# A change to a kernel

A Trainium2 kernel in raw Bass. Each change is traced through the code before it is run; then its result is given, and at the end why.

## The inputs

The reference program's inputs, by name, type and shape:

~~~text
x: float32 [12500, 256]
src: int32 [200000]
dst: int32 [200000]
edge_weight1: float32 [200000, 1]
L0_gnn_Wq: float32 [256, 256]
L0_gnn_Wk: float32 [256, 256]
L0_gnn_Wv: float32 [256, 256]
L0_gnn_Wp: float32 [256, 256]
L0_gnn_bp: float32 [256]
L0_gnn_ln1_g: float32 [256]
L0_gnn_ln1_b: float32 [256]
L0_gnn_ln2_g: float32 [256]
L0_gnn_ln2_b: float32 [256]
L0_gnn_W1: float32 [256, 1024]
L0_gnn_b1: float32 [1024]
L0_gnn_W2: float32 [1024, 256]
L0_gnn_b2: float32 [256]
L1_gnn_W_lin: float32 [256, 256]
L1_gnn_b_lin: float32 [256]
L1_gnn_W_gat: float32 [256, 256]
L1_gnn_attn_l: float32 [8, 32]
L1_gnn_attn_r: float32 [8, 32]
L1_gnn_gat_bias: float32 [256]
~~~

## The kernel

This version passes the check below. Parts that the changes do not touch are left out, as marked.

~~~python
from contextlib import ExitStack
import concourse.bass as bass
from concourse import mybir
F32 = mybir.dt.float32
I32 = mybir.dt.int32
ALU = mybir.AluOpType
ACT = mybir.ActivationFunctionType
AXX = mybir.AxisListType.X
P = 128
N, D, H, E = 12500, 256, 8, 200000
HD = D // H
FFN = 4 * D
# ... lines 13 to 16 left out
NSPAN = -(-E // SPAN)
ST = 8
CH = 2 * ST
RW = CH + 1
# ... lines 21 to 28 left out
BIG = 1.0e30
# ... lines 30 to 37 left out
class Chain:
    def __init__(self, eng, sem, per):
        self.eng, self.sem, self.per, self.k, self.n = eng, sem, per, 0, 0
    def start(self, n):
        self.k, self.n = 0, n
    def did(self, ins):
        ins.then_inc(self.sem, 1)
        self.k += 1
    def sync(self):
        self.eng.wait_ge(self.sem, self.n * self.per + self.k)
    def seq(self, ins):
        self.did(ins)
        self.sync()
    def end(self):
        assert self.k == self.per, (self.k, self.per)
class Blk:
    def __init__(self, n, layer):
        self.n, self.layer, self.c = n, layer, n + layer * NB
        self.par, self.tri, self.half = n % 2, n % 3, n // 2
        self.live = 0 <= n < NB
# ... lines 58 to 84 left out
def build(nc, x, last, edges, span_src, Wq, Wk, Wv, Wp, bp, g1, b1n, g2, b2n, W1, b1, W2, b2,
          Wl, bl, Wg, al, ar, gb, out):
    ctx = ExitStack()
    with ctx:
        def sb(name, shape, dt=F32):
            return ctx.enter_context(nc.sbuf_tensor(name, shape, dt))
# ... lines 91 to 102 left out
        ident = sb("ident", [P, P])
        ones = sb("ones", [P, P])
# ... lines 105 to 126 left out
        qs = sb("qs", [P, ST, D])
        erq = sb("erq", [P, ST, H])
        oh = sb("oh", [P, 3, CH, P])
        oht = sb("oht", [P, 2, 4, P])
        oh0 = sb("oh0", [P, 2, 2])
        prod = sb("prod", [P, 2, 2, D])
        absd = sb("absd", [P, 2, 4, P])
        ev = sb("ev", [P, 4, 2, HV])
        acc = sb("acc", [P, 2, ST, HV])
# ... lines 136 to 154 stand in the diff
        bank = [ctx.enter_context(nc.psum_tensor(f"bank{i}", [P, 512], F32)) for i in range(8)]
        used = [0]
        def carve(n):
            a = used[0]
            used[0] += n
            assert used[0] <= GW
            return Gf[:, a:a + n]
        st = sb("st", [P, 4, 6])
        mv = sb("mv", [P, 4, 2])
# ... lines 164 to 206 left out
        cmpe = [ev[:, :, :, :].rearrange("p a k n -> p (a k n)")[:, c * NT:(c + 1) * NT] for c in range(LC)]
        S_ = {}
        for name in """const_made gather_free stats_made setup_loaded path_dve path_pe w_loaded
            q_x0 q_x1 q_x2 q_x3 q_dve q_rstd q_relu q_tr q_hT q_mm q_ka q_st0 q_st1 q_st2 q_st3 q_vq
            rec_ld rec_f slots sel_made x_mm x_cp fields mask_made er_made tables span_rdy rows_rdy
            m_w m_wge m_acc m_h m_x m_dve0 m_dve1 m_dve2 m_var1 m_var2 m_var3 m_rs1 m_rs2 m_rs3
            m_tr0 m_tr1 m_tr2 m_cp0 m_cp1 m_cp2 m_mm0 m_mm1 m_mm2 m_w1 m_gelu f_tr f_cp f_mm f_w
            m_sxm m_sh2 m_sft m_rdacc m_fo m_xmb f_neg0 f_lin m_xb m_hb m_h1b f_in0 f_in1 f_in2 f_in3 f_in4 f_in5 f_max f_rec f_att f_bias f_pos f_neg f_out f_st0 f_st1 f_st2""".split():
            S_[name] = sem(name)
# ... lines 216 to 222 stand in the diff
        gat = [[sem(f"gat{p}_{s}") for s in range(ST)] for p in range(2)]
        def gathered(layer, m):
            return 32 * (m // (2 * ST) + 1 + layer * len(range(m % (2 * ST), NSPAN, 2 * ST)))
        def ohs_made(B, s):
# ... lines 227 to 233 stand in the diff
        def hc(ap):
            return ap.rearrange("p (h c) -> p h c", h=H)
        def hv(ap):
            return ap.rearrange("p (h w) -> p h w", h=H)
        @block.sync
        def _(sp):
            sp.dma_start(last_i[:, :], last.rearrange("(p c) -> p c", c=LC)).then_inc(S_["setup_loaded"], 16)
            sp.dma_start(last_row, last.rearrange("(o n) -> o n", o=1)).then_inc(S_["setup_loaded"], 16)
            for w, src in ((w_v, Wv), (w_kq[:, :, 0:D], Wk), (w_kq[:, :, D:2 * D], Wq)):
# ... lines 243 to 280 left out
            def spans_of(layer, b):
                base = layer * (NSPAN + 1)
                return nc.values_load_multi_w_load_instructions(
                    ready_rows[layer][:, b * ST:(b + 1) * ST], engines=[mybir.EngineType.SP], min_val=base + 1,
                    max_val=base + NSPAN + 1)[1]
# ... lines 286 to 288 left out
            def q_phase():
# ... lines 290 to 298 left out
                for par in range(2):
                    sp.wait_ge(acs[0][par], 32 * (NB // 2))
# ... lines 301 to 331 left out
            def dst_rows(B, s, n):
                p, r = step_at(B, s - ST)
                if p.live:
# ... lines 335 to 351 left out
            for par in range(2):
                sp.wait_ge(acs[1][par], 32 * (NB // 2))
# ... lines 354 to 358 left out
                sp.dma_start(fin_xm[k], xm_tab[bass.ds(t * P, P), :]).then_inc(S_[f"f_in{k}"], 16)
                sp.dma_start(fin_h[k], h2t_tab[bass.ds(t * P, P), :]).then_inc(S_[f"f_in{k}"], 16)
            for t in range(NT):
                f_load(t)
            for k in range(3):
                sp.wait_ge(S_[f"f_st{k}"], 16 * len(range(k, NT, 3)))
        @block.gpsimd
        def _(pool):
            cm = S_["const_made"]
# ... lines 368 to 374 stand in the diff
                      allow_small_or_imprecise_dtypes=True).then_inc(cm, 1)
            pool.iota(steps[:, :], [[1, NS]], base=0, channel_multiplier=0,
                      allow_small_or_imprecise_dtypes=True).then_inc(cm, 1)
            pool.iota(spanid[:, :], [[1, LC]], base=0, channel_multiplier=LC,
                      allow_small_or_imprecise_dtypes=True).then_inc(cm, 1)
            pool.iota(span_row[:, :], [[P, LC]], base=0, channel_multiplier=1,
                      allow_small_or_imprecise_dtypes=True).then_inc(cm, 1)
            def rstd(k, ready, n, done):
# ... lines 383 to 389 stand in the diff
                tab = (kv_tab, ft_tab)[layer]
                for m in range(NSPAN + LAND[layer]):
                    if m < NSPAN:
                        old = m - SLOTS[layer]
                        if old >= 0:
                            if old % ST == 0:
                                free = nc.values_load_multi_w_load_instructions(
                                    free_row[0:1, old:min(old + ST, NSPAN)], engines=[mybir.EngineType.Pool],
                                    min_val=layer * NS + 1, max_val=layer * NS + NS)[1]
                            pool.wait_ge(E_["ev_made"], free[old % ST])
# ... lines 400 to 420 left out
            def m_turn(t):
                if on(2, t):
                    pool.wait_ge(S_["m_dve1"], M1 * (t - 2) + M1)
                    wait(pool, S_["m_dve2"], M2 * (t - 3) + 1)
                    pool.tensor_tensor(h1b, h1, v_b2, ALU.add).then_inc(S_["m_h1b"], 1)
# ... lines 426 to 428 left out
                if on(2, t):
                    pool.wait_ge(S_["m_x"], 16 * (t - 1))
                    wait(pool, S_["m_dve2"], M2 * (t - 3) + 5)
                    pool.tensor_tensor(xb, xt, v_b2n, ALU.add).then_inc(S_["m_xb"], 1)
                if on(0, t):
                    pool.wait_ge(S_["m_h"], 16 * (t + 1))
                    wait(pool, S_["m_dve1"], M1 * (t - 1) + 1)
                    pool.tensor_tensor(hb, ht, v_bp, ALU.add).then_inc(S_["m_hb"], 1)
                if on(3, t):
                    pool.wait_ge(S_["m_dve2"], M2 * (t - 3) + 5)
                    wait(pool, S_["m_sxm"], 16 * (t - 3))
                    pool.tensor_tensor(xmb, xm, v_blr, ALU.add).then_inc(S_["m_xmb"], 1)
            m_turns(pool, m_turn)
            pool.wait_ge(S_["m_sxm"], 16 * NT)
            pool.wait_ge(S_["m_sh2"], 16 * NT)
            pool.wait_ge(S_["m_sft"], 16 * NT)
            pool.wait_ge(S_["tables"], 9)
            gathers(1)
            for t in range(NT):
                pool.wait_ge(S_["f_att"], t + 1)
                wait(pool, S_["f_neg"], t - 2)
                pool.tensor_tensor(fin_b[t % 3], fin_a[t % 3], v_gb, ALU.add).then_inc(S_["f_bias"], 1)
        @block.scalar
# ... lines 452 to 458 stand in the diff
                    act.wait_ge(S_["q_dve"], QN * (t + 1))
                    wait(act, S_[f"q_st{a}"], 48 * laps[0])
                    act.activation(hts[a], qns[a], ACT.Relu).then_inc(S_["q_relu"], 1)
                if not isinstance(t, int) or 1 <= t <= NT:
                    act.wait_ge(S_["q_tr"], t)
                    wait(act, S_["q_mm"], t - 4)
                    copy(hTs[b], bank[b % 2][:, 0:D], S_["q_hT"])
                if not isinstance(t, int) or t >= 2:
                    act.wait_ge(S_["q_mm"], t - 1)
                    wait(act, S_[f"q_st{c}"], 48 * laps[2])
                    copy(kvos[c][:, 0:D], bank[2 + c % 2][:, 0:D], S_["q_ka"])
                    act.activation(qos[c], bank[2 + c % 2][:, D:2 * D], ACT.Copy,
                                   scale=float(HD) ** -0.5).then_inc(S_["q_ka"], 1)
                if isinstance(t, int) and t < 6:
                    step_records(t)
            def step_records(e):
                o = (dsts, prevs, bms)[e // 2]
# ... lines 476 to 481 stand in the diff
            tiles(act, q_turn)
            def distances(B, g):
                for k in range(4):
                    act.activation(absd[:, g % 2, k, :], lane[:, :], ACT.Abs, scale=-1.0,
                                   bias=dloc[:, B.n, 4 * g + k:4 * g + k + 1]).then_inc(E_["ohd"], 1)
            def onehots(B, g):
                act.wait_ge(E_["ohd"], 16 * B.c + 4 * g + 4)
                act.activation(oh[:, B.tri, 4 * g:4 * g + 4, :].rearrange("p c n -> p (c n)"),
                               absd[:, g % 2, :, :].rearrange("p c n -> p (c n)"), ACT.Relu, scale=-1.0,
                               bias=ones[:, 0:1]).then_inc(E_["oh_made"], 1)
            def turned(B, g):
                act.wait_ge(E_["oht_tr"], B.c * 4 + g + 1)
                if g == 2:
                    act.wait_ge(E_["oh0_made"], 2 * B.c + 2)
                copy(oht[:, g % 2, :, :].rearrange("p c n -> p (c n)"), bank[0][:, :], E_["oht_cp"])
            def first_node(B):
                act.wait_ge(E_["oht_cp"], ohs_made(B, 0) if B.layer else B.c * 4 + 1)
                copy(oh0[:, B.par, 0:1], oht[:, 0, 0, 0:1], E_["oh0_made"])
                act.activation(oh0[:, B.par, 1:2], oht[:, 0, 0, 0:1], ACT.Identity, scale=-1.0,
                               bias=ones[:, 0:1]).then_inc(E_["oh0_made"], 1)
            def link_rows(B):
# ... lines 503 to 532 stand in the diff
                act.wait_ge(E_["dmade"], B.c + 1)
                act.activation(ex[:, B.par, :], df[:, :], ACT.Exp).then_inc(E_["ex_made"], 1)
            def sum_store(layer, B, h):
                act.wait_ge(E_["accd"], B.c * ST + 4 * h + 4)
                r = (2 * B.n + h) * 4 * P
                act.dma_start(sums[r:r + 4 * P, :].rearrange("(p j) w -> p j w", j=4),
                              acc[:, B.par, 4 * h:4 * h + 4, :]).then_inc(acs[layer][B.par], 16)
            def er_rows(B, s):
                v = act.value_load(tile_row[0:1, bass.ds(B.n * ST + s, 1)], min_val=0, max_val=NT - 1)
                act.wait_ge(E_["qexp"], (B.c - 1) * ST + s + 1)
                copy(erq[:, s, :], er_all[:, bass.ds(v * H, H)], S_["er_made"])
            def edge_phase(layer):
                def turn(B):
                    A = B.on(-1)
# ... lines 547 to 555 stand in the diff
                        if s == 6 and B.live:
                            links(B)
                            if B.on(1).live:
                                first_node(B.on(1))
                        if s % 2 == 0:
                            C, r = step_at(B, s + 4)
                            if C.live and layer == 0:
                                turned(C, r // 2)
                            C, r = step_at(B, s + 6)
                            if C.live:
                                distances(C, r // 2)
                        else:
                            C, r = step_at(B, s + 5)
                            if C.live:
                                onehots(C, r // 2)
                        C, r = step_at(B, s - 15)
                        if C.live and r % 4 == 3:
                            sum_store(layer, C, r // 4)
                        if layer == 1:
                            C, r = step_at(B, s + 4)
                            if C.live:
                                er_rows(C, r)
                        if s == 1 and A.live:
                            entering(A)
                            carried(A)
                        if s == 3 and A.live:
                            weights(A)
# ... lines 583 to 597 left out
            def m_turn(t):
                if on(2, t):
                    act.wait_ge(S_["m_tr1"], t - 1)
                    copy(h1T, bank[4][:, 0:D], S_["m_cp1"])
# ... lines 602 to 608 left out
                if on(0, t):
                    act.wait_ge(S_["m_tr0"], t + 1)
                    copy(atT, bank[4][:, 0:D], S_["m_cp0"])
                if on(3, t):
# ... lines 613 to 616 left out
                    act.activation(h2T, bank[5][:, 0:D], ACT.Relu).then_inc(S_["m_cp2"], 1)
                if isinstance(t, int) and t == 0:
                    folded()
            def folded():
                for c in range(2):
                    act.activation(blr[:, c * P:(c + 1) * P], ones[:, :], ACT.Copy,
                                   scale=v_bl[:, c:c + 1]).then_inc(S_["f_cp"], 1)
                act.wait_ge(S_["f_tr"], 1)
                copy(w_lt, bank[6][:, :], S_["f_cp"])
                act.wait_ge(S_["f_mm"], 1)
                for b, w in ((5, w_lge[:, 0, :]), (7, w_lge[:, 1, :]), (3, v_lge)):
                    copy(w, bank[b][:, 0:D + 2 * H], S_["f_w"])
            m_turns(act, m_turn)
            edge_phase(1)
            act.activation(neg, ident[:, :], ACT.Copy, scale=-1.0).then_inc(S_["f_neg0"], 1)
            for t in range(NT + 3):
                if t < NT:
# ... lines 634 to 636 left out
                    act.activation(fin_p[t % 3], fin_b[t % 3], ACT.Relu).then_inc(S_["f_pos"], 1)
                    act.activation(fin_n[t % 3], fin_b[t % 3], ACT.Relu, scale=-0.01).then_inc(S_["f_neg"], 1)
                if t >= 3:
                    u = t - 3
                    rows = min(P, N - u * P)
                    act.wait_ge(S_["f_out"], u + 1)
                    act.dma_start(out[u * P:u * P + rows, :], fin_o[u % 3][0:rows, :]).then_inc(S_[f"f_st{u % 3}"], 16)
        @block.tensor
        def _(pe):
            def mm(o, a, r, first=True, end=True):
# ... lines 647 to 653 stand in the diff
                for k in range(2):
                    mm(bank[4 + k][:, 0:half], ones[:, :], cmp_[c][:, k * half:(k + 1) * half],
                       c == 0, c == LC - 1)
                m = mm(bank[6][:, 0:NT], ones[:, :], cmpe[c], c == 0, c == LC - 1)
            m.then_inc(S_["path_pe"], 1)
            pe.wait_ge(S_["w_loaded"], 48)
            def q_turn(t, slots, laps):
                _, b, c = slots
                if not isinstance(t, int) or 1 <= t <= NT:
                    pe.wait_ge(S_["q_relu"], t)
                    wait(pe, S_["q_hT"], t - 2)
                    tr(bank[b % 2][:, 0:P], hts[b][:, 0:P])
                    tr(bank[b % 2][:, P:D], hts[b][:, P:D]).then_inc(S_["q_tr"], 1)
                if not isinstance(t, int) or t >= 2:
# ... lines 668 to 670 left out
                    for k in range(2):
                        mm(bank[2 + c % 2][:, :], hTs[c][:, k * P:(k + 1) * P], w_kq[:, k, :], k == 0, k == 1)
                    for k in range(2):
                        m = mm(bank[4 + c % 2][:, 0:D], hTs[c][:, k * P:(k + 1) * P], w_v[:, k, :], k == 0, k == 1)
# ... lines 675 to 677 left out
            def step_records(e):
# ... lines 679 to 682 left out
                for j in range(LC):
                    w = min(P, NS - j * P)
                    o = bank[6 + j // 4][:, j % 4 * P:j % 4 * P + w]
                    if j:
                        mm(o, rec[:, j - 1, e * P:(e + 1) * P], sel[:, j - 1, P:P + w], True, False)
                    m = mm(o, rec[:, j, e * P:(e + 1) * P], sel[:, j, 0:w], j == 0, True)
                m.then_inc(S_["x_mm"], 1)
            tiles(pe, q_turn)
            def turns(B, g):
                pe.wait_ge(E_["oh_made"], B.c * 4 + g + 1)
                wait(pe, E_["oht_cp"], B.c * 4 + g)
                for k in range(4):
                    m = tr(bank[0][:, k * P:(k + 1) * P], oh[:, B.tri, 4 * g + k, :])
                m.then_inc(E_["oht_tr"], 1)
            def spread(layer, B, s):
# ... lines 698 to 710 left out
                for k in range(2):
                    if layer == 0:
                        m = mm(bank[2 + s % 2][:, k * D:(k + 1) * D], oht[:, (s // 2) % 2, 2 * (s % 2) + k, :], qs[:, s, :])
                    else:
                        m = mm(bank[2 + s % 2][:, k * H:(k + 1) * H], ohs[s][:, k * P:(k + 1) * P], erq[:, s, :])
                m.then_inc(E_["qexp"], 1)
            def agg(B, s):
                pe.wait_ge(E_["ev_made"], B.c * ST + s + 1)
                o = sums_bank(B, s)
                mm(o, oh[:, B.tri, 2 * s, :], ev[:, s % 4, 0, :], True, False)
                mm(o, oh[:, B.tri, 2 * s + 1, :], ev[:, s % 4, 1, :], False, True).then_inc(E_["agg"], 1)
            def scores_turned(B):
                pe.wait_ge(E_["smade"], B.c + 1)
# ... lines 724 to 742 stand in the diff
            def edge_phase(layer):
                def turn(B):
                    A = B.on(-1)
                    for s in range(ST):
                        if s == 0 and A.live:
                            scores_turned(A)
                        if s % 2 == 0 and layer == 0:
                            C, r = step_at(B, s + 4)
                            if C.live:
                                turns(C, r // 2)
                        C, r = step_at(B, s + 2)
                        if C.live:
                            spread(layer, C, r)
                        C, r = step_at(B, s - 12)
                        if C.live:
                            agg(C, r)
                        if s == 0 and A.live:
                            row_values(A)
                        if s == 1 and A.live:
# ... lines 762 to 769 stand in the diff
                for g in range(2 if layer == 0 else 0):
                    turns(z, g)
                for s in range(2):
# ... lines 773 to 778 stand in the diff
                def turned(b, at_, src, done):
                    tr(bank[b][:, at_:at_ + P], src[:, 0:P])
                    tr(bank[b][:, at_ + P:at_ + D], src[:, P:D]).then_inc(done, 1)
                def product(o, a, w, done):
                    for c in range(2):
                        m = mm(o, a[:, c * P:(c + 1) * P], w[:, c, :], c == 0, c == 1)
                    m.then_inc(done, 1)
                if on(2, t):
                    pe.wait_ge(S_["m_dve1"], M1 * (t - 2) + M1)
# ... lines 788 to 794 left out
                if on(2, t):
                    u = t - 2
                    pe.wait_ge(S_["m_cp1"], u + 1)
                    for f in range(FC):
                        for c in range(2):
                            m = mm(bank[2 + f // 4][:, (f % 4) * P:(f % 4 + 1) * P],
# ... lines 801 to 806 left out
                if on(2, t):
                    wait(pe, S_["m_dve2"], M2 * (u - 1) + 1)
                    for f in range(FC):
                        pe.wait_ge(S_["m_gelu"], FC * u + f + 1)
                        m = mm(bank[1][:, 0:D], gT[:, f * P:(f + 1) * P], w_2[:, f, :], f == 0, f == FC - 1)
# ... lines 812 to 821 left out
            def folded(product):
                for j in range(2):
                    for i in range(2):
                        m = tr(bank[6][:, (2 * j + i) * P:(2 * j + i + 1) * P], w_l[:, i, j * P:(j + 1) * P])
# ... lines 826 to 828 left out
                for i, b in ((0, 5), (1, 7)):
                    for j in range(2):
                        mm(bank[b][:, 0:D + 2 * H], w_lt[:, (2 * j + i) * P:(2 * j + i + 1) * P], w_ge[:, j, :],
# ... lines 832 to 836 left out
            for t in range(NT):
                k = t % FR
                o = bank[t % 3][:, 0:D]
                pe.wait_ge(S_[f"f_in{k}"], 48 * (t // FR + 1))
                wait(pe, S_["f_out"], t - 2)
                for c in range(2):
                    mm(o, fin_h[k][:, c * P:(c + 1) * P], w_l[:, c, :], c == 0, False)
                mm(o, ident[:, :], fin_xm[k], False, False)
                pe.wait_ge(S_["f_neg"], t + 1)
                mm(o, neg, fin_n[t % 3], False, True).then_inc(S_["f_lin"], 1)
# ... lines 847 to 861 stand in the diff
            c0.seq(V.tensor_copy(last_f[:, :], last_t[:, :]))
            c0.seq(V.tensor_tensor(last_s[:, :], last_f[:, :], spanid[:, :], ALU.add))
            for c in range(LC):
                V.tensor_scalar(cmp_[c], steps[:, :], last_s[:, c:c + 1], None,
                                ALU.is_gt).then_inc(S_["path_pe"], 1)
                V.tensor_scalar(cmpe[c], steps[:, 0:NT], last_f[:, c:c + 1], None,
                                ALU.is_ge).then_inc(S_["path_pe"], 1)
            dve.wait_ge(S_["path_pe"], 2 * LC + 1)
            half = NS // 2
            for k in range(2):
                c0.seq(V.tensor_tensor(tile_of[:, k * half:(k + 1) * half], steps[:, k * half:(k + 1) * half],
                                       bank[4 + k][:, 0:half], ALU.subtract))
            c0.seq(V.memset(same[:, 0:1], 0.0))
            c0.seq(V.tensor_tensor(same[:, 1:NS], tile_of[:, 1:NS], tile_of[:, 0:NS - 1], ALU.is_equal))
            c0.seq(V.tensor_tensor(endf[:, :], bank[6][0:1, 0:NT], steps[0:1, 0:NT], ALU.add))
            c0.seq(V.tensor_copy(endstep[:, :], endf[:, :]))
            c0.seq(V.tensor_scalar(endq[:, :], endstep[:, :], 2, None, ALU.logical_shift_right))
            c0.seq(V.scalar_tensor_tensor(endstep[:, :], endq[:, :], 4.0 * P - 4.0, endstep[:, :], ALU.mult, ALU.add))
            for k in range(2):
                c0.seq(V.tensor_copy(span_of[:, k * half:(k + 1) * half], bank[4 + k][:, 0:half]))
# ... lines 882 to 886 left out
            cq = Chain(dve, S_["q_dve"], QN)
            def q_turn(t, slots, laps):
                if not isinstance(t, int) or t < NT:
# ... lines 890 to 893 left out
                    cq.seq(V.bn_stats(st[:, 0, :], xts[a]))
                    dve.sem_inc(S_["stats_made"], 1)
                    cq.seq(V.bn_aggr(mv[:, 0, :], st[:, 0, :]))
                    V.tensor_scalar(vr[:, 0:1], mv[:, 0, 1:2], EPS, None, ALU.add).then_inc(S_["q_rstd"], 1)
                    dve.wait_ge(S_["q_rstd"], 2 * t + 2)
                    cq.did(V.tensor_scalar(qns[a], xts[a], mv[:, 0, 0:1], vr[:, 1:2],
                                           ALU.subtract, ALU.mult))
                    cq.end()
# ... lines 902 to 909 left out
            def fields(k):
                if k == 0:
                    dve.wait_ge(S_["x_cp"], 12)
                    V.tensor_tensor(lks[:, :, :], dsts, prevs, ALU.not_equal).then_inc(S_["fields"], 1)
                    V.scalar_tensor_tensor(dlocs[:, :, :], tile_of[:, :].unsqueeze(2).to_broadcast([P, NS, 2]), -float(P),
                                           dsts, ALU.mult, ALU.add).then_inc(S_["fields"], 1)
                else:
                    dve.wait_ge(S_["fields"], k + 1)
                if k == 0:
                    for layer in range(2):
# ... lines 920 to 922 left out
                        V.tensor_scalar(ready_rows[layer], span_of[r:r + 1, :], 1.0 + layer * (NSPAN + 1), None,
                                        ALU.add).then_inc(S_["tables"], 1)
                    V.tensor_scalar(last_row, last_row, 7, None, ALU.logical_shift_right).then_inc(S_["tables"], 1)
                if k == 1:
# ... lines 927 to 929 left out
                    V.scalar_tensor_tensor(free_row, last_row[:, 0:NSPAN], 1.0, steps[0:1, 0:NSPAN],
                                           ALU.add, ALU.add).then_inc(S_["tables"], 1)
                    V.tensor_scalar(tile_of[:, :], tile_of[:, :], float(P), span_row[:, 0:1],
                                    ALU.mult, ALU.add).then_inc(S_["slots"], 1)
# ... lines 934 to 940 left out
                if k == 3:
                    dve.wait_ge(S_["slots"], 5)
                    V.scalar_tensor_tensor(slot_rows[0], span_of[32:33, :], 2.0 * WIDTH[0], slot_rows[0],
                                           ALU.mult, ALU.add).then_inc(S_["tables"], 1)
                if k == 1:
                    V.scalar_tensor_tensor(mtv, dlocs[:, :, :], -float(P - 1), dlocs[:, :, :],
                                           ALU.add, ALU.mult).then_inc(S_["fields"], 1)
                if k == 2:
                    V.tensor_scalar(mtv, mtv, 0.0, -BIG, ALU.is_gt, ALU.mult).then_inc(S_["fields"], 1)
                if k == 3:
                    V.tensor_tensor(bms[:, :, :], bms[:, :, :], mtv, ALU.add).then_inc(S_["fields"], 1)
            def masks():
                V.tensor_scalar(free_row, free_row, float(NS), None, ALU.add).then_inc(S_["tables"], 1)
                V.scalar_tensor_tensor(bms[:, :, :], dlocs[:, :, :], -float(P - 1), dlocs[:, :, :],
                                       ALU.add, ALU.mult).then_inc(S_["mask_made"], 1)
                dve.wait_ge(S_["mask_made"], 1)
                V.tensor_scalar(bms[:, :, :], bms[:, :, :], 0.0, -BIG, ALU.is_gt, ALU.mult).then_inc(S_["mask_made"], 1)
# ... lines 958 to 972 left out
            def reduce(B, s):
                dve.wait_ge(E_["prodd"], B.c * ST + s + 1)
                V.tensor_reduce(hc(sred[:, :])[:, :, 2 * s:2 * s + 2].rearrange("p h c -> p c h"),
                                prod[:, s % 2, :, :].rearrange("p k (h w) -> p k h w", h=H), AXX,
                                ALU.add).then_inc(E_["redd"], 1)
            def scores(layer, B):
# ... lines 979 to 982 left out
                V.tensor_tensor(hc(S[:, :]), hc((sred, slk)[layer][:, :]),
                                bm[:, B.n, :].unsqueeze(1).to_broadcast([P, H, CH]),
                                ALU.add).then_inc(E_["smade"], 1)
            def el_er(B, s, at):
                dve.wait_ge(S_["rows_rdy"], B.c * ST + s + 1)
                dve.wait_ge(E_["qexp"], B.c * ST + s + 1)
                V.tensor_tensor(hc(sred[:, :])[:, :, 2 * s:2 * s + 2], step_rows(1, at)[:, :, HV:FTW].rearrange("p c h -> p h c"),
                                bank[2 + s % 2][:, 0:2 * H].rearrange("p (c h) -> p h c", h=H),
                                ALU.add).then_inc(E_["sadd"], 1)
            def members(B, s):
                dve.wait_ge(qld[s], 16 * (NB + B.n + 1))
                p, r = step_at(B, s - ST)
                if p.live:
# ... lines 996 to 1000 left out
            def leaky(B):
                dve.wait_ge(E_["sadd"], 9 * B.n + 8)
                V.scalar_tensor_tensor(slk[:, :], sred[:, :], 0.2, sred[:, :],
                                       ALU.mult, ALU.max).then_inc(E_["sadd"], 1)
            def chunk_scans(B):
                dve.wait_ge(E_["s_tr"], B.c + 1)
                dve.wait_ge(E_["ats_made"], B.c + 1)
                V.tensor_tensor_scan(scan1[:, :], ats[:, 0:P], bank[6][:, 1:P + 1], -BIG,
                                     ALU.add, ALU.max).then_inc(E_["scan_a"], 1)
# ... lines 1010 to 1027 stand in the diff
                                     ALU.add, ALU.max).then_inc(E_["scan_b"], 1)
                dve.wait_ge(E_["scan_b"], 2 * B.c + 1)
                V.tensor_tensor_scan(scan2[:, P:0:-1], ats[:, P:0:-1], scan1[:, P - 1::-1],
                                     bank[7][:, 385:386], ALU.add, ALU.max).then_inc(E_["scan_b"], 1)
            def below_maximum(B):
                dve.wait_ge(E_["m_tr"], B.c + 1)
                V.tensor_tensor(df[:, :], S[:, :], bank[6][:, 2 * P:3 * P],
                                ALU.subtract).then_inc(E_["dmade"], 1)
            def rescaled(B):
                dve.wait_ge(E_["rm_made"], B.c + 1)
                if B.n:
                    dve.wait_ge(E_["accd"], B.c * ST)
                V.tensor_tensor(hv(accr[:, :]), hv(acc[:, 1 - B.par, ST - 1, :]),
                                rm[:, B.par, :].unsqueeze(2).to_broadcast([P, H, HD + 1]),
                                ALU.mult).then_inc(E_["resc"], 1)
            def weigh(layer, B, s, at):
                if s == 0:
                    dve.wait_ge(E_["ex_made"], B.c + 1)
                val = step_rows(0, at)[:, :, KVW - HV:KVW] if layer == 0 else step_rows(1, at)[:, :, 0:HV]
                V.tensor_tensor(ev[:, s % 4, :, :].rearrange("p k (h w) -> p k h w", h=H),
                                val.rearrange("p k (h w) -> p k h w", h=H),
                                hc(ex[:, B.par, :])[:, :, 2 * s:2 * s + 2].rearrange("p h k -> p k h")
                                .unsqueeze(3).to_broadcast([P, 2, H, HD + 1]),
                                ALU.mult).then_inc(E_["ev_made"], 1)
            def add(layer, B, s):
                dve.wait_ge(E_["agg"], B.c * ST + s + 1)
                if s:
                    prev = acc[:, B.par, s - 1, :]
                    dve.wait_ge(E_["accd"], B.c * ST + s)
                else:
                    prev = accr[:, :]
                    dve.wait_ge(E_["resc"], B.c + 1)
                    wait(dve, acs[layer][B.par], 32 * B.half)
                V.scalar_tensor_tensor(acc[:, B.par, s, :], prev, same[:, B.n * ST + s:B.n * ST + s + 1], sums_bank(B, s),
                                       ALU.mult, ALU.add).then_inc(E_["accd"], 1)
            def edge_phase(layer):
                def turn(B):
                    A = B.on(-1)
                    first = B.n * ST
                    now = slots(layer, first) if B.live else None
                    lo, hi = max(first - 12, 0), min(first - 4, NS)
                    then = slots(layer, min(lo, NS - ST)) if lo < hi else None
                    for s in range(ST):
                        V_, v = step_at(B, s - 12)
                        W_, w = step_at(B, s - 14)
                        if B.live:
# ... lines 1074 to 1078 left out
                        if layer == 1 and C.live:
                            members(C, r)
                        if s == 3 and A.live:
                            below_maximum(A)
                        if s == 6 and A.live:
                            rescaled(A)
                        if V_.live:
                            weigh(layer, V_, v, then[first + s - 12 - min(lo, NS - ST)])
                        if s == 0 and A.live:
                            chunk_scans(A)
                        if s == 2 and A.live:
                            whole_scans(A)
                        if B.live:
# ... lines 1092 to 1095 left out
                        if s == 1 and A.live:
                            row_scans(A)
                        if W_.live:
                            add(layer, W_, w)
                        if s == 7 and B.live:
# ... lines 1101 to 1106 left out
            fresh(c0)
# ... lines 1108 to 1111 left out
            c1 = Chain(dve, E_["init1"], 99)
            c1.start(0)
            c1.seq(V.memset(fo[:, 0:HV], 1.0))
            def attention():
                for c in range(2):
                    for k, v in enumerate((v_al, v_ar)):
                        c1.seq(V.tensor_tensor(wtmp, w_ge[:, c, 0:D], v, ALU.mult))
                        c1.seq(V.tensor_reduce(w_ge[:, c, D + k * H:D + (k + 1) * H], hv(wtmp), AXX, ALU.add))
                dve.sem_inc(S_["m_wge"], 1)
            def stats(ch, k, src):
                ch.seq(V.bn_stats(st[:, k, :], src))
                dve.sem_inc(S_["stats_made"], 1)
                ch.seq(V.bn_aggr(mv[:, k, :], st[:, k, :]))
                V.tensor_scalar(vr[:, 2 * k:2 * k + 1], mv[:, k, 1:2], EPS, None, ALU.add).then_inc(S_[f"m_var{k}"], 1)
            def centre(ch, k, src, g, dst):
                ch.seq(V.scalar_tensor_tensor(dst, src, mv[:, k, 0:1], g, ALU.subtract, ALU.mult))
            def scale(ch, k, src, b, dst, n):
                dve.wait_ge(S_[f"m_rs{k}"], n + 1)
                ch.seq(V.scalar_tensor_tensor(dst, src, vr[:, 2 * k + 1:2 * k + 2], b, ALU.mult, ALU.add))
            def m_turn(t):
                if on(0, t):
                    ch = Chain(dve, S_["m_dve0"], M0)
                    ch.start(t)
                    dve.wait_ge(S_["m_acc"], 16 * (t + 1))
                    ch.seq(V.tensor_scalar(den[:, 0:H], hv(at_in)[:, :, HD], 1e-30, None, ALU.max))
                    ch.seq(V.reciprocal(den[:, H:2 * H], den[:, 0:H]))
                    wait(dve, S_["m_tr0"], t)
                    V.tensor_tensor(hv(at), hv(at_in)[:, :, 0:HD],
                                    den[:, H:2 * H].unsqueeze(2).to_broadcast([P, H, HD]),
                                    ALU.mult).then_inc(S_["m_rdacc"], 1)
                    ch.end()
                if on(3, t):
                    u = t - 3
                    ch = Chain(dve, S_["m_dve2"], M2)
                    ch.start(u)
                    dve.wait_ge(S_["m_mm1"], u + 1)
                    dve.wait_ge(S_["m_h1b"], u + 1)
                    ch.seq(V.tensor_tensor(z, bank[1][:, 0:D], h1b, ALU.add))
                    stats(ch, 2, z)
                    centre(ch, 2, z, v_g2, z2)
                if on(4, t):
                    dve.wait_ge(S_["m_mm2"], t - 3)
                    wait(dve, S_["m_sft"], 16 * (t - 4))
                    V.tensor_tensor(hv(fo[:, 0:HV])[:, :, 0:HD], hv(bank[7][:, 0:D]), hv(v_lge[:, 0:D]),
                                    ALU.add).then_inc(S_["m_fo"], 1)
                    V.tensor_tensor(fo[:, HV:FTW], bank[7][:, D:D + H], v_lge[:, D:D + H],
                                    ALU.add).then_inc(S_["m_fo"], 1)
                    V.tensor_tensor(er_all[:, bass.ds((t - 4) * H, H)], bank[7][:, D + H:D + 2 * H],
                                    v_lge[:, D + H:D + 2 * H], ALU.add).then_inc(S_["m_fo"], 1)
                if on(3, t):
                    dve.wait_ge(S_["m_xb"], u + 1)
                    wait(dve, S_["m_xmb"], u)
                    scale(ch, 2, z2, xb, xm, u)
                    stats(ch, 3, xm)
                if isinstance(t, int) and t == 1:
                    masks()
                if on(1, t):
                    c1_ = Chain(dve, S_["m_dve1"], M1)
# ... lines 1170 to 1172 left out
                    c1_.did(V.tensor_tensor(y, bank[0][:, 0:D], hb, ALU.add))
                if on(3, t):
                    dve.wait_ge(S_["m_rs3"], u + 1)
                    wait(dve, S_["m_tr2"], u)
                    ch.seq(V.tensor_scalar(h2, xm, mv[:, 3, 0:1], vr[:, 7:8], ALU.subtract, ALU.mult))
                    ch.end()
                if on(1, t):
# ... lines 1180 to 1184 left out
                    scale(c1_, 1, y2, v_b1n, h1, t - 1)
                    c1_.end()
# ... lines 1187 to 1193 left out
            def f_turn(t):
# ... lines 1195 to 1198 left out
                if t >= 3:
# ... lines 1200 to 1202 left out
                    V.tensor_tensor(fin_o[u % 3], fin_p[u % 3], bank[u % 3][:, 0:D], ALU.add).then_inc(S_["f_out"], 1)
                if t < NT:
# ... lines 1205 to 1208 left out
                    V.tensor_tensor(hv(fin_a[t % 3]), src[:, :, 0:HD],
                                    d[:, H:2 * H].unsqueeze(2).to_broadcast([P, H, HD]), ALU.mult).then_inc(S_["f_att"], 1)
# ... lines 1211 to 1241 left out
~~~

## The check

Each version is built for the chip and then run in the instruction-level simulator with its race detector on. The run must end, and the outputs must be finite and agree with the reference within bounds. A version can fail by a data race, a semaphore race, a deadlock, NaN or inf, wrong values, a read of memory that it has not written, or a refusal by the build. The simulator fills memory that was never written with NaN and refuses most reads of bytes that still belong to an earlier tile. The race detector takes semaphore waits and drains, with what follows from them, as order. Queue order serves between TensorE's matmuls and transposes, except in the row-tile case below; on another engine it does not order a compute instruction's write after an earlier compute instruction's read, whatever the distance. It also counts as data races, when nothing orders them, two engines on one PSUM bank and 32-partition quadrant, reads included; two matmuls from different row tiles of one tiling mode into one bank and quadrant; and two Pool instructions in which different Q7 cores both read or both write the same 16 partitions, the cores being counted from each operand's start partition. A wait on an engine's compute instruction covers its earlier compute instructions. Most reads of SBUF or PSUM bytes last written under another tensor's name are refused, padding included.

## Change 1, to the kernel above

~~~diff
--- before.py
+++ after.py
@@ -136,19 +136,22 @@
         accr = sb("accr", [P, HV])
         arep = sb("arep", [P, P])
         ats = sb("ats", [P, P + 1])
-        wa = sb("wa", [P, 1])
+        wa = sb("wa", [P, 3])
         sred = sb("sred", [P, P])
         slk = sb("slk", [P, P])
         S = sb("S", [P, P])
-        scan1 = sb("scan1", [P, P])
-        scan2 = sb("scan2", [P, P + 1])
-        wlf = sb("wlf", [1, 3, H * RW + 1])
-        U = sb("U", [1, H * RW + 1])
-        Y = sb("Y", [1, H * RW + 1])
-        ct = sb("ct", [1, H])
-        xy = sb("xy", [1, 2, P])
-        rx = sb("rx", [1, H])
-        rexp = sb("rexp", [1, H])
+        scan1_0 = sb("scan1", [P, P + 1])
+        scan1, last_0 = scan1_0[:, 0:P], scan1_0[:, P - 1:P + 1]
+        scan2_0 = sb("scan2", [P, P + 2])
+        scan2, first_0 = scan2_0[:, 1:P + 2], scan2_0[:, 0:2]
+        anti = sb("anti", [P, P])
+        minus_first = sb("minus_first", [2, P])
+        plus_second = sb("plus_second", [2, P])
+        wv = sb("wv", [2, 2, H * RW + 1])
+        uy = sb("uy", [2, H * RW])
+        xy = sb("xy", [2, 2, P])
+        rx = sb("rx", [P, H])
+        rexp = sb("rexp", [P, H])
         rm = sb("rm", [P, 2, H])
         df = sb("df", [P, P])
         ex = sb("ex", [P, 2, P])
@@ -216,7 +219,7 @@
         E_ = {}
         for name in """arep_made pat ats_made ohd oh_made oht_tr
             oht_cp oh0_made qexp prodd redd sadd smade s_tr scan_a rows_mm rows_cp row carried xy_cp cols_mm scan_b rx_made
-            r_exp r_mm rm_made m_tr dmade ex_made ev_made agg accd resc init0 init1""".split():
+            r_exp r_mm rm_made m_tr signs dmade ex_made ev_made agg accd resc init0 init1""".split():
             E_[name] = sem(name)
         qld = [sem(f"qld{s}") for s in range(ST)]
         acs = [[sem(f"acs{layer}{p}") for p in range(2)] for layer in range(2)]
@@ -227,7 +230,6 @@
             return 4 * NB + B.n * ST + s + 1
         def sums_bank(B, s):
             return bank[(4, 5, 1)[(B.c * ST + s) % 3]][:, 0:HV]
-        ROW = 3
         M0, M1, M2 = 2, 5, 8
         QN = 3
         block = ctx.enter_context(nc.Block())
@@ -368,7 +370,10 @@
             pool.memset(ident[:, :], 0.0).then_inc(cm, 1)
             pool.memset(ones[:, :], 1.0).then_inc(cm, 1)
             pool.memset(mhalf[:, :], -0.5).then_inc(cm, 1)
-            pool.wait_ge(cm, 3)
+            pool.memset(anti[:, :], 0.0).then_inc(cm, 1)
+            pool.wait_ge(cm, 4)
+            pool.affine_select(out=anti[:, :], in_=anti[:, :], compare_op=ALU.not_equal, fill=1.0,
+                               base=1 - P, pattern=[[1, P]], channel_multiplier=1).then_inc(cm, 1)
             pool.affine_select(out=ident[:, :], in_=ident[:, :], compare_op=ALU.not_equal, fill=1.0,
                                base=0, pattern=[[-1, P]], channel_multiplier=1).then_inc(cm, 1)
             pool.iota(lane[:, :], [[1, P]], base=0, channel_multiplier=0,
@@ -383,7 +388,7 @@
                 pool.wait_ge(ready, n + 1)
                 pool.tensor_tensor(vr[:, 2 * k + 1:2 * k + 2], vr[:, 2 * k:2 * k + 1], mhalf[:, :],
                                    ALU.pow).then_inc(done, 1)
-            pool.wait_ge(cm, 8)
+            pool.wait_ge(cm, 10)
             with pool.Fori(0, NT) as t:
                 rstd(0, S_["q_rstd"], 2 * t, S_["q_rstd"])
             def gathers(layer):
@@ -452,7 +457,7 @@
         def _(act):
             def copy(o, i_, s):
                 act.activation(o, i_, ACT.Copy).then_inc(s, 1)
-            act.wait_ge(S_["const_made"], 8)
+            act.wait_ge(S_["const_made"], 10)
             def q_turn(t, slots, laps):
                 a, b, c = slots
                 if not isinstance(t, int) or t < NT:
@@ -476,6 +481,9 @@
                 act.wait_ge(S_["x_mm"], e + 1)
                 copy(o[:, 0:512, e % 2], bank[6][:, :], S_["x_cp"])
                 copy(o[:, 512:NS, e % 2], bank[7][:, 0:NS - 512], S_["x_cp"])
+            act.activation(minus_first[0:2, :], ident[0:2, 0:1].to_broadcast([2, P]), ACT.Copy,
+                           scale=-1.0).then_inc(E_["signs"], 1)
+            copy(plus_second[0:2, :], ident[0:2, 1:2].to_broadcast([2, P]), E_["signs"])
             for c in range(LC):
                 act.wait_ge(S_["rec_ld"], 16 * LC)
                 copy(rec[:, c, 0:4 * P], reci[:, c, 0:4 * P], S_["rec_f"])
@@ -503,30 +511,30 @@
                 act.activation(hc(arep[:, :]), lk[:, B.n, :].unsqueeze(1).to_broadcast([P, H, CH]), ACT.Copy,
                                scale=-BIG).then_inc(E_["arep_made"], 1)
             def factors(B):
-                act.wait_ge(E_["r_mm"], B.c + 1)
+                act.wait_ge(E_["r_exp"], B.c + 1)
                 act.wait_ge(E_["oh0_made"], 2 * B.c + 2)
-                act.activation(rm[:, B.par, :], bank[7][:, 392:392 + H], ACT.Identity, scale=oh0[:, B.par, 0:1],
+                act.activation(rm[:, B.par, :], rexp[:, :], ACT.Identity, scale=oh0[:, B.par, 0:1],
                                bias=oh0[:, B.par, 1:2]).then_inc(E_["rm_made"], 1)
             def carried(B):
-                copy(wlf[0:1, 1, 0:H * RW].rearrange("p (h c) -> p h c", c=RW)[:, :, 0],
-                     U[0:1, 0:H * RW].rearrange("p (h c) -> p h c", c=RW)[:, :, CH], E_["carried"])
+                copy(wv[0:1, 1, 0:H * RW].rearrange("p (h c) -> p h c", c=RW)[:, :, 0],
+                     uy[0:1, :].rearrange("p (h c) -> p h c", c=RW)[:, :, CH], E_["carried"])
             def links(B):
                 act.wait_ge(E_["pat"], B.c + 1)
                 act.activation(ats[:, 0:P], bank[7][:, 0:P], ACT.Copy,
-                               accum_out=wa[:, 0:1]).then_inc(E_["ats_made"], 1)
+                               accum_out=wa[:, 1:2]).then_inc(E_["ats_made"], 1)
             def row_values(B):
                 act.wait_ge(E_["rows_mm"], B.c + 1)
-                copy(wlf[0:1, :, 1:].rearrange("p q (h c) -> p q h c", c=RW)[:, :, :, 0:CH],
-                     bank[7][0:1, 0:3 * P].rearrange("p (q h c) -> p q h c", q=3, c=CH), E_["rows_cp"])
+                copy(wv[0:2, :, 1:].rearrange("p q (h c) -> p q h c", c=RW)[:, :, :, 0:CH],
+                     bank[7][0:2, 0:2 * P].rearrange("p (q h c) -> p q h c", q=2, c=CH), E_["rows_cp"])
             def entering(B):
-                act.wait_ge(E_["row"], ROW * B.c + 2)
-                copy(xy[0:1, 0, :].rearrange("p (h c) -> p h c", c=CH),
-                     U[0:1, 0:H * RW].rearrange("p (h c) -> p h c", c=RW)[:, :, 0:CH], E_["xy_cp"])
-                copy(xy[0:1, 1, :].rearrange("p (h c) -> p h c", c=CH),
-                     Y[0:1, 1:].rearrange("p (h c) -> p h c", c=RW)[:, :, 1:RW], E_["xy_cp"])
+                act.wait_ge(E_["row"], B.c + 1)
+                before = uy[0:2, :].rearrange("p (h c) -> p h c", c=RW)[:, :, 0:CH]
+                copy(xy[0:2, 0, :].rearrange("p (h c) -> p h c", c=CH), before, E_["xy_cp"])
+                copy(xy[0:2, 1, :].rearrange("p (h c) -> p h c", c=CH), before[:, ::-1, ::-1], E_["xy_cp"])
             def rescale(B):
-                act.wait_ge(E_["row"], ROW * B.c + 3)
-                act.activation(rx[:, :], ct[:, :], ACT.Relu).then_inc(E_["rx_made"], 1)
+                act.wait_ge(E_["r_mm"], B.c + 1)
+                act.wait_ge(E_["scan_b"], 2 * B.c + 2)
+                act.activation(rx[:, :], bank[7][:, 392:392 + H], ACT.Relu).then_inc(E_["rx_made"], 1)
                 act.wait_ge(E_["rx_made"], B.c + 1)
                 act.activation(rexp[:, :], rx[:, :], ACT.Exp, scale=-1.0).then_inc(E_["r_exp"], 1)
             def weights(B):
@@ -547,9 +555,8 @@
                     for s in range(ST):
                         if s == 1 and A.live:
                             row_values(A)
-                        if s == 2 and A.live:
+                        if s == 4 and A.live:
                             rescale(A)
-                        if s == 4 and A.live:
                             factors(A)
                         if s == 4 and B.live:
                             link_rows(B)
@@ -647,7 +654,7 @@
                 return nc.tensor.matmul(o, a, r, start=first, stop=end)
             def tr(o, i_):
                 return nc.tensor.transpose(o, i_, ident[:, :])
-            pe.wait_ge(S_["const_made"], 8)
+            pe.wait_ge(S_["const_made"], 10)
             pe.wait_ge(S_["path_pe"], 2 * LC)
             half = NS // 2
             for c in range(LC):
@@ -724,19 +731,21 @@
                 tr(bank[6][:, 1:P + 1], S[:, :]).then_inc(E_["s_tr"], 1)
             def row_values(B):
                 pe.wait_ge(E_["scan_a"], 2 * B.c + 2)
-                for q, v in enumerate((wa[:, 0:1], scan1[:, P - 1:P], scan2[:, 0:1])):
-                    m = tr(bank[7][0:1, q * P:(q + 1) * P], v)
+                for q, (ahead, back) in enumerate(((wa[:, 1:3], wa[:, 0:2]), (last_0, first_0))):
+                    mm(bank[7][0:2, q * P:(q + 1) * P], ahead, ident[:, :], True, False)
+                    m = mm(bank[7][0:2, q * P:(q + 1) * P], back, anti[:, :], False, True)
                 m.then_inc(E_["rows_mm"], 1)
             def columns(B):
                 pe.wait_ge(E_["xy_cp"], 2 * B.c + 2)
-                nc.tensor.transpose(bank[7][:, 384:385], xy[0:1, 0, :], ident[0:1, 0:1])
-                nc.tensor.transpose(bank[7][:, 385:386], xy[0:1, 1, :], ident[0:1, 0:1]).then_inc(E_["cols_mm"], 1)
+                mm(bank[7][:, 392:392 + H], minus_first[0:2, :],
+                   uy[0:2, :].rearrange("p (h c) -> p h c", c=RW)[:, :, 0], True, False)
+                mm(bank[7][:, 392:392 + H], plus_second[0:2, :],
+                   uy[0:2, H * RW - 1::-RW], False, True).then_inc(E_["r_mm"], 1)
+                mm(bank[7][:, 384:385], xy[0:2, 0, :], ident[0:2, 0:1])
+                mm(bank[7][:, 385:386], xy[0:2, 1, :], ident[0:2, 1:2]).then_inc(E_["cols_mm"], 1)
             def maxima_turned(B):
                 pe.wait_ge(E_["scan_b"], 2 * B.c + 2)
                 tr(bank[6][:, 2 * P:3 * P], scan2[:, 1:P + 1]).then_inc(E_["m_tr"], 1)
-            def rescale(B):
-                pe.wait_ge(E_["r_exp"], B.c + 1)
-                mm(bank[7][:, 392:392 + H], ones[0:1, :], rexp[0:1, :]).then_inc(E_["r_mm"], 1)
             def links_turned(B):
                 pe.wait_ge(E_["arep_made"], B.c + 1)
                 tr(bank[7][:, 0:P], arep[:, :]).then_inc(E_["pat"], 1)
@@ -762,8 +771,6 @@
                             columns(A)
                         if s == 2 and A.live:
                             maxima_turned(A)
-                        if s == 3 and A.live:
-                            rescale(A)
                         if s == 5 and B.live:
                             links_turned(B)
                 z = Blk(0, layer)
@@ -773,6 +780,7 @@
                     spread(layer, z, s)
                 for b in range(NB + 2):
                     turn(Blk(b, layer))
+            pe.wait_ge(E_["signs"], 2)
             edge_phase(0)
             pe.wait_ge(S_["m_w"], 16 * 18)
             def m_turn(t):
@@ -847,15 +855,18 @@
         @block.vector
         def _(dve):
             V = nc.vector
-            dve.wait_ge(S_["const_made"], 8)
+            dve.wait_ge(S_["const_made"], 10)
             dve.wait_ge(S_["setup_loaded"], 32)
             def fresh(ch):
-                ch.did(V.memset(wlf[:, :, :], -BIG))
+                ch.did(V.memset(wv[:, :, :], -BIG))
                 ch.did(V.memset(bank[6][:, 0:1], -BIG))
                 ch.seq(V.memset(acc[:, 1, ST - 1, :], 0.0))
             c0 = Chain(dve, E_["init0"], 99)
             c0.start(0)
             c0.did(V.memset(ats[:, P:P + 1], 0.0))
+            c0.did(V.memset(wa[:, :], 0.0))
+            c0.did(V.memset(scan1_0[:, P:P + 1], 0.0))
+            c0.did(V.memset(scan2_0[:, 0:1], 0.0))
             for kvo in kvos:
                 c0.did(V.memset(kvo[:, D:KVW], 1.0))
             c0.seq(V.tensor_scalar(last_t[:, :], last_i[:, :], 7, None, ALU.logical_shift_right))
@@ -1010,18 +1021,9 @@
                 V.tensor_tensor_scan(scan2[:, P::-1], ats[:, P::-1], bank[6][:, P::-1], -BIG,
                                      ALU.add, ALU.max).then_inc(E_["scan_a"], 1)
             def row_scans(B):
-                r = Chain(dve, E_["row"], ROW)
-                r.start(B.c)
                 dve.wait_ge(E_["rows_cp"], B.c + 1)
-                w_, l_, f_ = [wlf[0:1, q, :] for q in range(3)]
-                n = H * RW
-                r.did(V.tensor_tensor_scan(U[0:1, 0:n], w_[:, 0:n], l_[:, 0:n], -BIG, ALU.add, ALU.max))
-                r.seq(V.tensor_tensor_scan(Y[0:1, n:0:-1], w_[:, n:0:-1], f_[:, n:0:-1], -BIG,
-                                           ALU.add, ALU.max))
-                u_ = U[0:1, 0:n].rearrange("p (h c) -> p h c", c=RW)
-                y_ = Y[0:1, 1:].rearrange("p (h c) -> p h c", c=RW)
-                r.did(V.tensor_tensor(ct[:, :], y_[:, :, 0], u_[:, :, 0], ALU.subtract))
-                r.end()
+                V.tensor_tensor_scan(uy[0:2, :], wv[0:2, 0, 0:H * RW], wv[0:2, 1, 0:H * RW], -BIG,
+                                     ALU.add, ALU.max).then_inc(E_["row"], 1)
             def whole_scans(B):
                 dve.wait_ge(E_["cols_mm"], B.c + 1)
                 V.tensor_tensor_scan(scan1[:, :], ats[:, 0:P], bank[6][:, 1:P + 1], bank[7][:, 384:385],
~~~

### Trace

1. The hunks, in order.
- SBUF: `wa` [P,3]; `scan1_0`, `scan2_0` gain a pad column, with views `last_0`, `first_0`; new `anti`, `minus_first`, `plus_second`, `wv`, `uy`; `xy` on 2 partitions; `rx`, `rexp` on P.
- New semaphore `signs`; `ROW` removed.
- Pool builds `anti`; `const_made` waits go 8 to 10.
- ACT writes the sign rows; `factors` reads `rexp`; `carried`, `row_values`, `entering` use `wv`, `uy`; `links` accumulates into `wa[:,1:2]`; `rescale` reads `bank[7][:,392:400]` and moves to s == 4.
- PE: `row_values` and `columns` become matmuls into bank 7; PE `rescale` removed; wait `signs >= 2`.
- DVE: three pad memsets; `row_scans` is one scan, `row` +1 per block.

2. Constants. `cm` increments: 4 memsets, 2 `affine_select`, 4 iotas = 10, matching every wait. `wait_ge(cm, 4)` precedes both selects. `anti` is filled where `1-P + p + j == 0`, so j = 127-p: the anti-diagonal. `signs` gets 2 increments, and PE waits for both before `edge_phase(0)`. `minus_first` is row 0 = -1, row 1 = -0; `plus_second` is row 0 = 0, row 1 = 1.

3. First writers of the pads. `wa` columns 0 and 2, `scan1_0[:,128]` and `scan2_0[:,0]` are zeroed on the `c0` chain, and the next `c0.seq` waits for them. `scan2 = scan2_0[:,1:130]`, so `scan2[:, P::-1]` writes columns 129..1 and spares column 0. `wv` is filled with -BIG by `fresh`. `uy` is written whole (136 columns, both rows) before any read. No unwritten byte is read.

4. Values of PE `row_values`. For q = 0, `wa[:,1:3]` times `ident` gives row 0 = wa, row 1 = 0. `wa[:,0:2]` times `anti` adds row 0 = 0, row 1 = wa reversed. For q = 1, row 0 = `scan1[:,127]` and row 1 = `scan2[:,0]` reversed. The Trainium skill, PSUM — Partial Sum Buffer, states that a start matmul clears the written bits of the bank and quadrant, not the data. Group q = 0 closes before q = 1 starts, so both sums survive. In `columns` the 392 group also closes before the starts at 384 and 385.

5. Values of the scan. Row 1 position i holds mirrored data, so `uy[1,i]` = old `Y[n-i]` with n = 136. Old `ct[h]` = `Y[1+17h] - U[17h]`; `Y[1+17h]` = `uy[1,135-17h]`, which is `uy[:, 135::-17]`: 135, 118, ..., 16, eight entries. The matmul forms `-uy[0,17h] + uy[1,135-17h]`. Old `xy[1,h,c]` = `Y[2+17h+c]` = `uy[1,134-17h-c]`; the reversed `before` gives 17(7-h)+15-c = 134-17h-c. Separators of row 1 stay -BIG, since `carried` writes row 0 only. Multiples of -1e30 stay finite, so the zero multipliers give no NaN. The reversed patterns on ACT and TensorE operands count element steps along the free dims; whether the builder takes negative steps there, the Trainium skill does not say.

6. Semaphore counts. `row`, `r_mm`, `rx_made`, `r_exp` each get +1 per block and are awaited at `B.c + 1`. For c = 0, PE `columns` waits `xy_cp >= 2`, behind ACT's `row >= 1`, so its reads of `uy` follow the scan. No cycle: ACT `rescale` at s = 4 waits `scan_b >= 2c+2` from DVE s = 2, which needs `cols_mm` from PE s = 1, which needs `entering` at ACT s = 1.

7. Bank 7, block c = 0, in order.
- PE `row_values` writes; ACT copies after `rows_mm >= 1`.
- PE `columns` waits `xy_cp >= 2`, covering that earlier ACT copy.
- ACT `rescale` waits `scan_b >= 2`: this follows DVE's reads of 384/385, which follow `cols_mm`, the last PE write. The added wait closes the ACT/DVE and ACT/PE pairs.
- PE `links_turned` waits `arep_made`, issued by `link_rows` after `rescale` on ACT at s = 4, so ACT's read is covered, and DVE's through it.
- Next `row_values` waits `scan_a`, behind `ats_made`, which covers `links` and every earlier ACT read.
Bank 7 has one engine at a time.

8. Waits lost with `row_scans`. The old chain had `r.seq`, a DVE wait for both row scans, issued after `chunk_scans`; it is gone. What did it order? `chunk_scans(A)` writes `scan1` and `scan2` and reads `ats`, `bank[6]`. `whole_scans` rewrites `scan1` after `cols_mm >= c+1`, which follows PE `row_values`, which waited `scan_a >= 2c+2`. That chain covers both the rewrite and PE's reads of `last_0`, `first_0`. It also covered earlier DVE work such as `product`, `weigh` and `add` of slot 0; the later `scan_b >= 2c+1` self-wait at s = 2 remains and covers DVE instructions issued before it.

9. Rewrites of the new buffers across blocks.
- `uy` rewritten by `row_scans(c+1)` after `rows_cp >= c+2`: covers ACT's `entering(c)` and `carried(c)`; PE's read in `columns(c)` precedes PE `row_values(c+1)`, hence `rows_mm`.
- `wv` columns written by ACT `row_values(c+1)`: DVE's read was covered by ACT's `row >= c+1` wait. `carried(c)` writes columns 0, 17, ..., 119 of q = 1 after that same wait in `entering`; `row_values` writes 1+17h+c, disjoint. The next scan waits `rows_cp`, covering `carried`.
- `xy` rewritten by `entering(c+1)`: behind `row`, `rows_cp`, `rows_mm(c+1)`, after `columns(c)` on PE.
- `wa[:,1:2]` rewritten by `links` after `pat`, later on PE than `row_values`.

10. Same-engine pairs on ACT. `factors` reads `rexp` after `r_exp >= c+1`. Is the rewrite of `rexp` in `rescale(c+1)` ordered after that read? It waits `rx_made >= c+2`, an ACT instruction later than `factors(c)`, which covers it. `rx` rewrite at c+1 follows the `r_exp >= c+1` wait in `factors(c)`. `rm[par]` is written at the same slot as before; its reader `rescaled(c-2)` precedes on DVE the `scan_b` increment that `rescale(c)` awaits.

11. Waits lost with PE `rescale`: `r_exp >= c+1` at PE s = 3 ordered later PE work after ACT s = 2 and DVE's `ct`. PE s = 2 keeps `scan_b >= 2c+2`, later on DVE than `ct` was. PE s = 4 `turns` waits `oht_cp`; `spread` waits are in lines 698 to 710, left out. `agg` at s = 3 rewrites the sums bank of step-3, read by `add` at DVE s = 2; it waits `ev_made` from `weigh` at s = 3, issued after that `add`. In layer 1 the bank 2/3 reuse depends on the omitted waits and is not decided here. Conversely ACT gains `scan_b` and loses only `row`, which `entering` still awaits.

12. Last block: turn NB runs `rescale`, `factors` for c = NB-1 without `links_turned`; later bank 7 writes by PE lie in partly omitted lines, and ACT's read at s = 4 sits where the old `factors` read stood. SBUF growth is a few KiB per partition; the total cannot be formed.

13. Weighing. Counts agree, the mirrored indices reproduce the old values, and each reuse has a wait. The riskiest new access is ACT's read of `bank[7][:,392:400]` beside DVE's reads of 384/385, closed by `act.wait_ge(E_["scan_b"], 2 * B.c + 2)`. Residual risks are a build refusal of reversed operands or of space, and an order lost in omitted lines. The version is forecast to pass.

Verdict before the run: it passes the check (chance of passing: 66 in 100).

### Result

The version passed the check. It also gave the right result on a Trainium2 chip.

## Why change 1 passed

A near version failed with a data race:

~~~text
PsumBankConflict: PSUM bank conflict (core 0): DVE READ(bank7) and the earlier PE WRITE(bank7) both use PSUM bank 7, partitions 0-31, and nothing orders them: the earlier instruction is PE instruction #749 and engine DVE is only synchronized with PE instructions through #747.
Prior Instruction I-101944 :  PE Matmult out=[dt.float32@bank7_set+392:[[512, 128], [1, 8]]] in=[dt.float32@uy_set+135:[[136, 2], [-17, 8]], dt.float32@plus_second_set:[[128, 2], [1, 128]]] start_tensor_calc=False stop_tensor_calc=True tile_size=(32, 128) tile_position=(0, 0)  update:S[r_mm]++1
[cut]
~~~

From that version to this one:

~~~diff
--- before.py
+++ after.py
@@ -534,4 +534,5 @@
             def rescale(B):
                 act.wait_ge(E_["r_mm"], B.c + 1)
+                act.wait_ge(E_["scan_b"], 2 * B.c + 2)
                 act.activation(rx[:, :], bank[7][:, 392:392 + H], ACT.Relu).then_inc(E_["rx_made"], 1)
                 act.wait_ge(E_["rx_made"], B.c + 1)
@@ -555,7 +556,6 @@
                         if s == 1 and A.live:
                             row_values(A)
-                        if s == 2 and A.live:
+                        if s == 4 and A.live:
                             rescale(A)
-                        if s == 4 and A.live:
                             factors(A)
                         if s == 4 and B.live:
@@ -738,10 +738,10 @@
             def columns(B):
                 pe.wait_ge(E_["xy_cp"], 2 * B.c + 2)
-                mm(bank[7][:, 384:385], xy[0:2, 0, :], ident[0:2, 0:1])
-                mm(bank[7][:, 385:386], xy[0:2, 1, :], ident[0:2, 1:2]).then_inc(E_["cols_mm"], 1)
                 mm(bank[7][:, 392:392 + H], minus_first[0:2, :],
                    uy[0:2, :].rearrange("p (h c) -> p h c", c=RW)[:, :, 0], True, False)
                 mm(bank[7][:, 392:392 + H], plus_second[0:2, :],
                    uy[0:2, H * RW - 1::-RW], False, True).then_inc(E_["r_mm"], 1)
+                mm(bank[7][:, 384:385], xy[0:2, 0, :], ident[0:2, 0:1])
+                mm(bank[7][:, 385:386], xy[0:2, 1, :], ident[0:2, 1:2]).then_inc(E_["cols_mm"], 1)
             def maxima_turned(B):
                 pe.wait_ge(E_["scan_b"], 2 * B.c + 2)
~~~

The most fragile place was PSUM bank 7, where the change moves the PE write of `bank[7][:, 392:392 + H]` into `columns`, beside the columns 384 and 385 that DVE's `whole_scans` reads. The rule comes from the check, the message and the Trainium skill, PSUM — Partial Sum Buffer: two engines on one bank and quadrant collide even on disjoint columns.

In the passing `columns`, the matmul that increments `cols_mm` is the last of four PE writes to the bank, so `dve.wait_ge(E_["cols_mm"], B.c + 1)` covers all four.

In the near version the two 392 matmuls came after the `cols_mm` increment. The message names the second of them, reading `uy_set+135` with step -17 and updating `r_mm`, as PE #749, while DVE is synchronized only through #747, two instructions earlier: likely the `cols_mm` matmul. The DVE instruction is cut from the message; it is likely the scan in `whole_scans` that reads column 384.

The added `act.wait_ge(E_["scan_b"], 2 * B.c + 2)` keeps ACT's read of the 392 columns apart from DVE's reads; a version lacking only that wait was not run. Moving `rescale` to s == 4 places it after DVE's `whole_scans` slot; its need alone was not run either.

The trace in hindsight. Step 7 decided it, noting that `cols_mm` marks "the last PE write"; step 13 ranked the ACT/DVE pair above the PE/DVE pair that the near run hit. Step 11 is right that the earlier user of the sums bank is read by `add` at DVE s = 2: `agg` runs step s - 12, the bank repeats every three steps, and `add` runs step s - 14. Its "loses only `row`" is too strong: `r_mm` moved from PE s = 3 to PE s = 1, so ACT's wait on it no longer covers PE's work between the two; the run shows no fault from that. Step 12 is false in "a few KiB": by the printed shapes the net growth is 420 bytes per partition before any padding. Steps 11 and 12 rested on left-out lines. The run settles reversed operands and space.

To carry over. When a matmul is added to a PSUM bank that another engine reads, check that what the reader awaits covers the last PE write to that bank and quadrant ahead of its read, directly or through another engine, even if the columns are disjoint, and that a second reading engine is ordered against the first.
